# A change to a kernel

A Trainium2 kernel in Tile for eight cores. Each change is traced through the code before it is run; then its result is given, and at the end why.

## The inputs

From the reference program:

~~~python
kernel_name = 'mk_xattn_ffn_d1_seqx_r4_4d04ca'
~~~

The reference program's inputs, by name, type and shape, before any split over the cores:

~~~text
x: bfloat16 [8, 512, 256]
ctx_1024: bfloat16 [8, 512, 256]
L0_xattn_wq_w: bfloat16 [256, 256]
L0_xattn_wq_b: bfloat16 [256]
L0_xattn_wk_w: bfloat16 [256, 256]
L0_xattn_wk_b: bfloat16 [256]
L0_xattn_wv_w: bfloat16 [256, 256]
L0_xattn_wv_b: bfloat16 [256]
L0_xattn_wo_w: bfloat16 [256, 256]
L0_xattn_wo_b: bfloat16 [256]
L0_ffn_router_w: bfloat16 [8, 256]
L0_ffn_w1: bfloat16 [8, 256, 1024]
L0_ffn_w2: bfloat16 [8, 1024, 256]
~~~

## The kernel

This version passes the check below.

~~~python
import concourse.tile as tile
import concourse.bass as bass
from concourse import libnrt, mybir
F32 = mybir.dt.float32
BF = mybir.dt.bfloat16
I32 = mybir.dt.int32
U32 = mybir.dt.uint32
I16 = mybir.dt.int16
AF = mybir.ActivationFunctionType
ALU = mybir.AluOpType
AX = mybir.AxisListType
PA = libnrt.PhysicalAddress
ALL8 = ("core_a", "core_b", "hbm")
def input_shard_spec():
    return {"x": (ALL8, None, None), "ctx_1024": (ALL8, None, None)}
def kernel(tc, ins, outs):
    nc = tc.nc
    out = outs[0]
    x_d = ins["x"]
    c_d = ins["ctx_1024"]
    with (
        tc.sbuf_pool(name="const", bufs=1) as cp,
        tc.sbuf_pool(name="work", bufs=1) as wp,
        tc.psum_pool(name="ps", bufs=1) as ps,
    ):
        E = mybir.EngineType
        x_sb = cp.tile([128, 4, 256], BF, name="x_sb")
        c_sb = cp.tile([128, 4, 256], BF, name="c_sb")
        wsb = {nm: cp.tile([128, 2, 256], BF, name=nm + "_sb") for nm in ("wk", "wq", "wv", "wo")}
        def load_x(eng, dst, src, i):
            eng.dma_start(out=dst[:, 2 * i:2 * i + 2, :],
                          in_=src[0, i * 256:(i + 1) * 256, :].rearrange("(p a) d -> p a d", p=128))
        def load_w(eng, nm):
            eng.dma_start(out=wsb[nm][:], in_=ins[f"L0_xattn_{nm}_w"].rearrange("(a p) d -> p a d", p=128))
        load_x(nc.sync, x_sb, x_d, 0)
        load_x(nc.scalar, c_sb, c_d, 0)
        load_w(nc.sync, "wk")
        load_x(nc.scalar, c_sb, c_d, 1)
        load_w(nc.sync, "wq")
        nc.scalar.preload_act_table_set("natural_log_exp_and_others")
        ones = cp.tile([128, 128], BF, name="ones")
        nc.vector.memset(ones[:], 1.0)
        zeros = cp.tile([128, 512], BF, name="zeros")
        nc.vector.memset(zeros[:], 0.0)
        ident = cp.tile([128, 128], BF, name="ident")
        nc.gpsimd.affine_select(out=ident[:], in_=ones[:], pattern=[[-1, 128]], compare_op=ALU.is_equal,
                                fill=0.0, base=0, channel_multiplier=1)
        brow = cp.tile([1, 2, 256], BF, name="brow")
        bvo = cp.tile([128, 2, 256], BF, name="bvo")
        for i, nm in ((1, "wk"), (0, "wq")):
            nc.gpsimd.dma_start(out=brow[:, i, :], in_=ins[f"L0_xattn_{nm}_b"][None, :])
        load_x(nc.sync, x_sb, x_d, 1)
        load_w(nc.sync, "wv")
        load_w(nc.sync, "wo")
        for i, nm in ((2, "wv"), (3, "wo")):
            nc.sync.dma_start(out=bvo[:, i - 2, :], in_=ins[f"L0_xattn_{nm}_b"][None, :].broadcast_to([128, 256]))
        r_sb = cp.tile([8, 256], BF, name="r_sb")
        nc.sync.dma_start(out=r_sb[:], in_=ins["L0_ffn_router_w"][:, :])
        w1_sb = cp.tile([128, 8, 2, 1024], BF, name="w1_sb")
        w2_sb = cp.tile([128, 8, 8, 256], BF, name="w2_sb")
        def load_experts():
            for e in range(8):
                nc.sync.dma_start(out=w1_sb[:, e], in_=ins["L0_ffn_w1"][e].rearrange("(c p) h -> p c h", p=128))
                nc.sync.dma_start(out=w2_sb[:, e], in_=ins["L0_ffn_w2"][e].rearrange("(m p) d -> p m d", p=128))
        hm0 = cp.tile([128, 8], F32, name="hm0")
        hmask = cp.tile([128, 8], F32, name="hmask")
        nc.gpsimd.affine_select(out=hm0[:], in_=ones[:, 0:8], pattern=[[-16, 8]], compare_op=ALU.is_ge,
                                fill=0.0, base=0, channel_multiplier=1)
        nc.gpsimd.affine_select(out=hmask[:], in_=hm0[:], pattern=[[16, 8]], compare_op=ALU.is_ge,
                                fill=0.0, base=15, channel_multiplier=-1)
        epst = cp.tile([128, 1], F32, name="epst")
        nc.vector.memset(epst[:], 1e-5)
        v_aug = cp.tile([128, 4, 16, 17], BF, name="v_aug")
        nc.gpsimd.memset(v_aug[:, :, :, 16:17], 1.0)
        mone = cp.tile([128, 2], F32, name="mone")
        nc.gpsimd.memset(mone[:], -1.0)
        euler = cp.tile([128, 8], F32, name="euler")
        nc.gpsimd.memset(euler[:], 2.718281828459045)
        gatew = cp.tile([128, 8], F32, name="gatew")
        nc.gpsimd.memset(gatew[:, 0:2], 1.0)
        nc.gpsimd.memset(gatew[:, 2:8], 1e-9)
        mhalf = cp.tile([128, 2], F32, name="mhalf")
        nc.gpsimd.memset(mhalf[:], -0.5)
        triu = cp.tile([128, 128], BF, name="triu")
        nc.gpsimd.affine_select(out=triu[:], in_=ones[:], pattern=[[1, 128]], compare_op=ALU.is_gt,
                                fill=0.0, base=0, channel_multiplier=-1)
        iota0 = cp.tile([128, 512], I16, name="iota0")
        nc.gpsimd.iota(iota0[:], [[1, 512]], base=0, channel_multiplier=0, allow_small_or_imprecise_dtypes=True)
        iota8 = cp.tile([128, 8], F32, name="iota8")
        nc.gpsimd.iota(iota8[:], [[1, 8]], base=0, channel_multiplier=0, allow_small_or_imprecise_dtypes=True)
        ys = [cp.tile([128, 2, 256], BF, name=f"ys{i}") for i in range(4)]
        xsall = [cp.tile([128, 2, 768], BF, name=f"xsall{i}") for i in range(2)]
        for i in range(4):
            nc.gpsimd.memset(ys[i][:], 0.0)
        for i in range(2):
            nc.gpsimd.memset(xsall[i][:, :, 512:768], 0.0)
        def bank(shape, dt, name):
            return ps.tile(shape, dt, name=name, tag="b", bufs=3)
        def big(shape, dt, name):
            return ps.tile(shape, dt, name=name, tag="sc", bufs=2)
        def ln_stats(src):
            st = wp.tile([128, 2, 6], F32, name="st", bufs=2)
            mv = wp.tile([128, 2, 2], F32, name="mv", bufs=2)
            for a in range(2):
                nc.vector.bn_stats(out=st[:, a, :], in_=src[a])
            for a in range(2):
                nc.vector.bn_aggr(out=mv[:, a, :], in_=st[:, a, :])
            return mv
        def ln_rstd(mv, on_act, rs=None):
            if rs is None:
                rs = wp.tile([128, 2], F32, name="rs0", bufs=2)
            if on_act:
                nc.scalar.activation(rs[:], mv[:, :, 1], AF.Ln, bias=epst[:])
                nc.scalar.activation(rs[:], rs[:], AF.Exp, scale=-0.5)
            else:
                nc.vector.tensor_scalar(out=rs[:], in0=mv[:, :, 1], scalar1=1e-5, scalar2=None, op0=ALU.add)
                nc.gpsimd.tensor_tensor(out=rs[:], in0=rs[:], in1=mhalf[:], op=ALU.pow)
            return rs
        def ln_apply(src, mv, rs):
            xn = wp.tile([128, 2, 256], BF, name="xn", bufs=3)
            for a in range(2):
                nc.vector.tensor_scalar(out=xn[:, a, :], in0=src[a], scalar1=mv[:, a, 0:1], scalar2=rs[:, a:a + 1],
                                        op0=ALU.subtract, op1=ALU.mult)
            return xn
        def transpose_pair(src):
            p = bank([128, 2, 256], BF, "tpp")
            transpose_into(p, src)
            return p
        def transpose_into(p, src):
            for a in range(2):
                for c in range(2):
                    nc.tensor.transpose(p[:, c, a * 128:(a + 1) * 128], src[:, a, c * 128:(c + 1) * 128], ident[:])
        wT = {}
        def transpose_weight(nm, on_act=False):
            p = transpose_pair(wsb[nm])
            wT[nm] = cp.tile([128, 2, 256], BF, name=nm + "T")
            if on_act:
                nc.scalar.copy(wT[nm][:], p[:])
            else:
                nc.vector.tensor_copy(wT[nm][:], p[:])
        cT = cp.tile([128, 2, 512], BF, name="cT")
        kT = cp.tile([128, 2, 512], BF, name="kT")
        kz = cp.tile([128, 16, 512], BF, name="kz")
        xnT = cp.tile([128, 2, 512], BF, name="xnT")
        qT = cp.tile([128, 2, 512], BF, name="qT")
        bcol = cp.tile([128, 4], F32, name="bcol")
        rT = cp.tile([128, 2, 8], BF, name="rT")
        res = cp.tile([128, 4, 256], BF, name="res")
        def make_c(i, on_act):
            p = transpose_pair(c_sb[:, 2 * i:2 * i + 2, :])
            if on_act:
                nc.scalar.copy(cT[:, :, i * 256:(i + 1) * 256], p[:])
            else:
                nc.vector.tensor_copy(cT[:, :, i * 256:(i + 1) * 256], p[:])
        def make_bcol():
            bcp = bank([128, 4], F32, "bcp")
            for i in range(2):
                for c in range(2):
                    nc.tensor.matmul(bcp[:, 2 * i + c:2 * i + c + 1], lhsT=brow[0:1, i, c * 128:(c + 1) * 128],
                                     rhs=ones[0:1, 0:1], start=True, stop=True)
            nc.vector.tensor_copy(bcol[:], bcp[:])
        def make_k(G, on_act):
            kp = bank([128, 512], F32, "kp")
            for c in range(2):
                nc.tensor.matmul(kp[:], lhsT=wT["wk"][:, c, G * 128:(G + 1) * 128], rhs=cT[:, c, :],
                                 start=c == 0, stop=c == 1)
            if on_act:
                nc.scalar.activation(kT[:, G, :], kp[:], AF.Identity, bias=bcol[:, 2 + G:3 + G])
            else:
                nc.vector.tensor_scalar(out=kT[:, G, :], in0=kp[:], scalar1=bcol[:, 2 + G:3 + G], scalar2=None,
                                        op0=ALU.add)
        def make_kz(h):
            nc.vector.tensor_scalar(out=kz[:, h, :], in0=kT[:, h // 8, :], scalar1=hmask[:, h % 8:h % 8 + 1],
                                    scalar2=None, op0=ALU.mult)
        def q_proj(hf, Gs, on_act=False):
            for G in Gs:
                qp = bank([128, 256], F32, "qp")
                for c in range(2):
                    nc.tensor.matmul(qp[:], lhsT=wT["wq"][:, c, G * 128:(G + 1) * 128],
                                     rhs=xnT[:, c, hf * 256:(hf + 1) * 256], start=c == 0, stop=c == 1)
                if on_act:
                    nc.scalar.activation(qT[:, G, hf * 256:(hf + 1) * 256], qp[:], AF.Identity, bias=bcol[:, G:G + 1])
                else:
                    nc.vector.tensor_scalar(out=qT[:, G, hf * 256:(hf + 1) * 256], in0=qp[:],
                                            scalar1=bcol[:, G:G + 1], scalar2=None, op0=ALU.add)
        def x_src(hf):
            return [x_sb[:, 2 * hf + a, :] for a in range(2)]
        def xn_transposed(hf, xn):
            p = transpose_pair(xn)
            nc.vector.tensor_copy(xnT[:, :, hf * 256:(hf + 1) * 256], p[:])
        def make_v(a2):
            vp = bank([128, 2, 256], F32, "vp")
            for a in range(2):
                s0 = (2 * a2 + a) * 128
                for c in range(2):
                    nc.tensor.matmul(vp[:, a, :], lhsT=cT[:, c, s0:s0 + 128], rhs=wT["wv"][:, c, :],
                                     start=c == 0, stop=c == 1)
            for a in range(2):
                nc.vector.tensor_tensor(out=v_aug[:, 2 * a2 + a, :, 0:16],
                                        in0=vp[:, a, :].rearrange("p (h d) -> p h d", h=16),
                                        in1=bvo[:, 0, :].rearrange("p (h d) -> p h d", h=16), op=ALU.add)
        def make_rT():
            rTp = bank([128, 2, 8], BF, "rTp")
            for c in range(2):
                nc.tensor.transpose(rTp[:, c, :], r_sb[:, c * 128:(c + 1) * 128], ident[0:8, 0:8])
            nc.vector.tensor_copy(rT[:], rTp[:])
        scs, pts, avs, ats, rds = {}, {}, {}, {}, {}
        def qk(u):
            hf, h = divmod(u, 16)
            sc = big([128, 4, 256], F32, "sc")
            for st in range(4):
                nc.tensor.matmul(sc[:, st, :], lhsT=kz[:, h, st * 128:(st + 1) * 128],
                                 rhs=qT[:, h // 8, hf * 256:(hf + 1) * 256], start=True, stop=True)
            scs[u] = sc
        def ex(u):
            pt = wp.tile([128, 4, 256], BF, name="pt", bufs=5)
            nc.scalar.activation(pt[:], scs.pop(u)[:], AF.Exp, scale=0.25)
            pts[u] = pt
        def av(u):
            hf, h = divmod(u, 16)
            G, j = divmod(h, 8)
            if j == 0:
                avs[hf, G] = ps.tile([128, 2, 8, 17], F32, name="av", bufs=1)
                if G == 0:
                    ats[hf] = wp.tile([128, 2, 256], BF, name="at", bufs=2)
                    rds[hf] = wp.tile([128, 2, 2, 8, 1], F32, name="rd", bufs=2)
            o = avs[hf, G]
            pt = pts.pop(u)
            for a in range(2):
                for st in range(4):
                    nc.tensor.matmul(o[:, a, j, :], lhsT=pt[:, st, a * 128:(a + 1) * 128],
                                     rhs=v_aug[:, st, h, :], start=st == 0, stop=st == 3)
            if j == 7:
                rd = rds[hf][:, G]
                nc.vector.reciprocal(rd, o[:, :, :, 16:17])
                nc.vector.tensor_tensor(
                    out=ats[hf][:, :, G * 128:(G + 1) * 128].rearrange("p a (h d) -> p a h d", h=8),
                    in0=o[:, :, :, 0:16], in1=rd.broadcast_to([128, 2, 8, 16]), op=ALU.mult)
        bad = {}
        def check_rows(hf, r):
            rd = rds[hf][:].rearrange("p g a h o -> p (g a h o)")
            cl = wp.tile([128, 32], F32, name="cl", bufs=2)
            ok = wp.tile([128, 32], BF, name="ok", bufs=2)
            nc.vector.tensor_scalar(out=cl[:], in0=rd, scalar1=1e-30, scalar2=1e25, op0=ALU.max, op1=ALU.min)
            nc.vector.tensor_tensor(out=ok[:], in0=cl[:], in1=rd, op=ALU.is_equal)
            yield
            cnt = bank([128, 32], F32, "cnt")
            nc.tensor.matmul(cnt[:], lhsT=ones[:], rhs=ok[:], start=True, stop=True)
            tot = wp.tile([1, 1], F32, name="tot", bufs=2)
            nc.vector.reduce_sum(out=tot[:], in_=cnt[0:1, :], axis=AX.X)
            toti = wp.tile([1, 1], I32, name="toti", bufs=2)
            nc.vector.tensor_scalar(out=toti[:], in0=tot[:], scalar1=-1.0, scalar2=4096.0, op0=ALU.mult, op1=ALU.add)
            yield
            bad[hf] = nc.values_load(toti[0:1, 0:1], min_val=0, max_val=4096,
                                     skip_runtime_bounds_check_because="a count of 4096 zeros and ones")
            yield
            with tc.If(bad[hf] != 0, label=f"guard{hf}"):
                one = ps.tile([128, 512], F32, name="av", bufs=1) if hf else bank([128, 512], F32, "one")
                safe_attention(hf, one)
                redo = project(hf, r, one)
                if hf:
                    step(redo)
                else:
                    drain(redo)
            yield
        def safe_attention(hf, sc):
            tp = sc[:].bitcast(BF)[:, 0:512].rearrange("p (s t) -> p s t", s=4)
            with tc.For_i(0, 8) as j:
                for G in range(2):
                    for a in range(2):
                        nc.tensor.matmul(sc[:], lhsT=qT[:, G, hf * 256 + a * 128:hf * 256 + (a + 1) * 128],
                                         rhs=kz[:, bass.ds(j + 8 * G, 1), :].rearrange("p o s -> p (o s)"),
                                         start=True, stop=True)
                        mx = wp.tile([128, 1], F32, name="gmx")
                        nc.vector.reduce_max(out=mx[:], in_=sc[:], axis=AX.X)
                        sh = wp.tile([128, 512], F32, name="gsh")
                        nc.vector.tensor_scalar(out=sh[:], in0=sc[:], scalar1=mx[:], scalar2=0.25,
                                                op0=ALU.subtract, op1=ALU.mult)
                        prt = wp.tile([128, 2, 512], BF, name="gpr")
                        pr = prt[:, 0, :]
                        nc.gpsimd.tensor_tensor(out=pr, in0=euler[:, 0:1].broadcast_to([128, 512]), in1=sh[:],
                                                op=ALU.pow)
                        for st in range(4):
                            nc.tensor.transpose(tp[:, st, :], pr[:, st * 128:(st + 1) * 128], ident[:])
                        pt = prt[:, 1, :].rearrange("p (s t) -> p s t", s=4)
                        nc.vector.tensor_copy(pt, tp)
                        for st in range(4):
                            nc.tensor.matmul(sc[:, 0:17], lhsT=pt[:, st, :],
                                             rhs=v_aug[:, st, bass.ds(j + 8 * G, 1), :].rearrange("p o d -> p (o d)"),
                                             start=st == 0, stop=st == 3)
                        rd = wp.tile([128, 1], F32, name="grd")
                        nc.vector.reciprocal(rd[:], sc[:, 16:17])
                        nc.vector.tensor_scalar(out=ats[hf][:, a, bass.ds(j * 16 + G * 128, 16)], in0=sc[:, 0:16],
                                                scalar1=rd[:], scalar2=None, op0=ALU.mult)
        def project(hf, r, one=None):
            if "x2" not in r:
                r.update(aT=wp.tile([128, 2, 256], BF, name="aT", bufs=2),
                         x2=wp.tile([128, 2, 256], F32, name="x2", bufs=2),
                         st=wp.tile([128, 2, 6], F32, name="st", bufs=2),
                         mv=wp.tile([128, 2, 2], F32, name="mv", bufs=2),
                         rs=wp.tile([128, 2], F32, name="rs", bufs=2))
            aT, x2, st, mv, rs = (r[k] for k in ("aT", "x2", "st", "mv", "rs"))
            for a in range(2 if one is None or hf == 0 else 0):
                nc.gpsimd.tensor_tensor(out=x2[:, a, :], in0=x_sb[:, 2 * hf + a, :], in1=bvo[:, 1, :], op=ALU.add)
            if one is None:
                p = transpose_pair(ats[hf])
                nc.vector.tensor_copy(aT[:], p[:])
            else:
                p = one[:].bitcast(BF)[:, 0:512].rearrange("p (c t) -> p c t", c=2)
                transpose_into(p, ats[hf])
                nc.vector.tensor_copy(aT[:], p)
            yield
            if one is None:
                op = [bank([128, 256], F32, "op")[:] for _ in range(2)]
            else:
                op = [one[:, a * 256:(a + 1) * 256] for a in range(2)]
            for a in range(2):
                for G in range(2):
                    nc.tensor.matmul(op[a], lhsT=aT[:, G, a * 128:(a + 1) * 128], rhs=wT["wo"][:, G, :],
                                     start=G == 0, stop=G == 1)
                nc.vector.tensor_tensor(out=x2[:, a, :], in0=op[a], in1=x2[:, a, :], op=ALU.add)
                nc.vector.bn_stats(out=st[:, a, :], in_=x2[:, a, :])
                if a:
                    for b in range(2):
                        nc.vector.bn_aggr(out=mv[:, b, :], in_=st[:, b, :])
                    ln_rstd(mv, False, rs)
                yield
        def chain(hf, r):
            yield from project(hf, r)
            mv, rs = r["mv"], r["rs"]
            src = [r["x2"][:, a, :] for a in range(2)]
            xn = ln_apply(src, mv, rs)
            yield
            p2 = transpose_pair(xn)
            xT = wp.tile([128, 2, 256], BF, name="xT", bufs=2)
            nc.vector.tensor_copy(xT[:], p2[:])
            yield
            lp = bank([128, 2, 8], F32, "lp")
            for a in range(2):
                for c in range(2):
                    nc.tensor.matmul(lp[:, a, :], lhsT=xT[:, c, a * 128:(a + 1) * 128], rhs=rT[:, c, :],
                                     start=c == 0, stop=c == 1)
            top = wp.tile([128, 2, 8], F32, name="top", bufs=2)
            idx = wp.tile([128, 2, 8, 1], U32, name="idx", bufs=2)
            for a in range(2):
                nc.vector.max(out=top[:, a, :], in_=lp[:, a, :])
            for a in range(2):
                nc.vector.max_index(out=idx[:, a, :, 0], in_max=top[:, a, :], in_values=lp[:, a, :])
            cmp = wp.tile([128, 2, 2, 2, 8], F32, name="cmp", bufs=2)
            for q, o in ((0, ALU.is_equal), (1, ALU.is_gt)):
                nc.vector.tensor_tensor(out=cmp[:, q], in0=iota8[:, None, None, :].broadcast_to([128, 2, 2, 8]),
                                        in1=idx[:, :, 0:2, :].broadcast_to([128, 2, 2, 8]), op=o)
            mk = wp.tile([128, 2, 2, 8], BF, name="mk", bufs=2)
            cv = cmp[:].rearrange("p q a k e -> p (q a) k e")
            nc.vector.tensor_tensor(out=mk[:].rearrange("p q a e -> p (q a) e"), in0=cv[:, :, 0, :], in1=cv[:, :, 1, :],
                                    op=ALU.add)
            dl = wp.tile([128, 2, 8], F32, name="dl", bufs=2)
            nc.vector.tensor_tensor(out=dl[:], in0=top[:], in1=top[:, :, 0:1].broadcast_to([128, 2, 8]), op=ALU.subtract)
            yield
            pp = bank([128, 4, 1, 8], F32, "pp")
            for i, terms in enumerate((
                ((triu, 0, 0), (ones, 1, 0), (ones, 1, 1)),
                ((ones, 0, 0), (triu, 0, 1), (ones, 1, 0), (ones, 1, 1)),
                ((ones, 0, 0), (ones, 0, 1)),
                ((ones, 1, 0), (ones, 1, 1)),
            )):
                for j, (w, q, a) in enumerate(terms):
                    nc.tensor.matmul(pp[:, i, 0, :], lhsT=w[:], rhs=mk[:, q, a, :], start=j == 0,
                                     stop=j == len(terms) - 1)
            gk = wp.tile([128, 2, 2, 8], F32, name="gk", bufs=2)
            nc.vector.tensor_tensor(out=gk[:], in0=cmp[:, 0], in1=pp[:, 0:2].broadcast_to([128, 2, 2, 8]), op=ALU.mult)
            ni = wp.tile([1, 8], I32, name="ni", bufs=2)
            nc.vector.tensor_scalar(out=ni[:], in0=pp[0:1, 2, 0, :], scalar1=1.0, scalar2=256.0, op0=ALU.max, op1=ALU.min)
            gp = wp.tile([128, 4], F32, name="gp", bufs=2)
            nc.vector.reduce_sum(out=gp[:], in_=gk[:].rearrange("p a k e -> p (a k) e"), axis=AX.X)
            ofi = wp.tile([1, 8], I32, name="ofi", bufs=2)
            nc.vector.tensor_scalar(out=ofi[:], in0=pp[0:1, 3, 0, :], scalar1=512.0, scalar2=None, op0=ALU.min)
            r.update(ni=ni, ofi=ofi, gp=gp, dl=dl)
            d0 = wp.tile([128, 2, 512], BF, name="d0", bufs=2)
            dis = wp.tile([128, 2, 512], BF, name="dis", bufs=2)
            r.update(d0=d0, dis=dis)
            for a in range(2):
                nc.vector.tensor_scalar(out=d0[:, a, :], in0=iota0[:], scalar1=gp[:, 2 * a:2 * a + 1], scalar2=None,
                                        op0=ALU.is_equal)
                nc.vector.tensor_scalar(out=dis[:, a, :], in0=iota0[:], scalar1=gp[:, 2 * a + 1:2 * a + 2],
                                        scalar2=None, op0=ALU.is_equal)
                nc.vector.tensor_tensor(out=dis[:, a, :], in0=dis[:, a, :], in1=d0[:, a, :], op=ALU.add)
                yield
            for c in range(2):
                xg = bank([128, 512], F32, "xg")
                for a in range(2):
                    nc.tensor.matmul(xg[:], lhsT=xn[:, a, c * 128:(c + 1) * 128], rhs=dis[:, a, :],
                                     start=a == 0, stop=a == 1)
                if c and hf:
                    nc.scalar.copy(xsall[hf][:, c, 0:512], xg[:])
                else:
                    nc.vector.tensor_copy(xsall[hf][:, c, 0:512], xg[:])
                yield
        def combine_matrix(hf, r):
            P = nc.gpsimd
            dl = r["dl"]
            if hf == 0:
                es = r["es"]
            else:
                es = wp.tile([128, 2, 8], F32, name="es", bufs=2)
                th = wp.tile([128, 2, 8], F32, name="th")
                td = wp.tile([128, 2, 8], F32, name="td")
                nc.scalar.activation(th[:], dl[:], AF.Tanh, scale=0.5)
                nc.vector.tensor_scalar(out=td[:], in0=th[:], scalar1=-1.0, scalar2=1.0, op0=ALU.mult, op1=ALU.add)
                nc.vector.reciprocal(td[:], td[:])
                nc.vector.scalar_tensor_tensor(out=es[:], in0=th[:], scalar=1.0, in1=td[:], op0=ALU.add, op1=ALU.mult)
            ew = wp.tile([128, 2, 8], F32, name="ew", bufs=2)
            P.tensor_tensor(out=ew[:], in0=es[:], in1=gatew[:, None, :].broadcast_to([128, 2, 8]), op=ALU.mult)
            h = 4
            while h:
                P.tensor_tensor(out=ew[:, :, 0:h], in0=ew[:, :, 0:h], in1=ew[:, :, h:2 * h], op=ALU.add)
                h //= 2
            zi = wp.tile([128, 2, 1], F32, name="zi", bufs=2)
            P.tensor_tensor(out=zi[:], in0=ew[:, :, 0:1], in1=mone[:].unsqueeze(2), op=ALU.pow)
            cw = wp.tile([128, 2, 2], F32, name="cw", bufs=2)
            P.tensor_tensor(out=cw[:], in0=es[:, :, 0:2], in1=zi[:].broadcast_to([128, 2, 2]), op=ALU.mult)
            cb = wp.tile([128, 2, 2], BF, name="cb", bufs=2)
            P.tensor_tensor(out=cb[:, :, 0], in0=cw[:, :, 0], in1=cw[:, :, 1], op=ALU.subtract)
            P.tensor_copy(cb[:, :, 1], cw[:, :, 1])
            yield
            gt = ps.tile([128, 4], F32, name="gt", tag="av", bufs=1)
            for b in range(4):
                for a in range(2):
                    for k, oh in enumerate(("d0", "dis")):
                        nc.tensor.matmul(gt[:, b:b + 1], lhsT=r[oh][:, a, b * 128:(b + 1) * 128], rhs=cb[:, a, k:k + 1],
                                         start=a + k == 0, stop=a + k == 2)
            gs = wp.tile([128, 4], F32, name="gs", bufs=2)
            nc.vector.tensor_copy(gs[:], gt[:])
            yield
            S = wp.tile([128, 4, 256], BF, name="S", bufs=2)
            r["S"] = S
            for b2 in range(2):
                sp = bank([128, 2, 256], BF, "sp")
                for b in range(2):
                    for a in range(2):
                        nc.tensor.transpose(sp[:, b, a * 128:(a + 1) * 128],
                                            r["dis"][:, a, (2 * b2 + b) * 128:(2 * b2 + b + 1) * 128], ident[:])
                for b in range(2):
                    g = gs[:, 2 * b2 + b:2 * b2 + b + 1]
                    if b2:
                        nc.scalar.activation(S[:, 2 * b2 + b, :], sp[:, b, :], AF.Identity, scale=g)
                    else:
                        nc.vector.tensor_scalar(out=S[:, b, :], in0=sp[:, b, :], scalar1=g, scalar2=None, op0=ALU.mult)
                yield
        def loads(eng, ap, lo, hi):
            _, vals = nc.values_load_multi_w_load_instructions(
                ap, engines=[eng.engine], min_val=lo, max_val=hi,
                skip_runtime_bounds_check_because="counts are clamped and offsets are partial sums of 512 one-hots")
            return vals
        shapes = {}
        def prep(hf, r, eng):
            n = loads(eng, r["ni"][0:1, 0:8], 1, 256)
            p = {nc.tensor: [], nc.scalar: [(256, 4)], nc.vector: [(256, 2)]}[eng]
            regs = [eng.shape_register(hf * 8 + e) for e in range(8)]
            for q in range(2):
                eng.move_shape(regs[4 * q:4 * q + 4], [[(1, n[e])] + p for e in range(4 * q, 4 * q + 4)])
            shapes[hf, eng] = regs
            if eng is nc.scalar and hf == 0:
                regs = [eng.shape_register(16 + e) for e in range(8)]
                for q in range(2):
                    eng.move_shape(regs[4 * q:4 * q + 4], [[(1, n[e]), (256, 2)] for e in range(4 * q, 4 * q + 4)])
                shapes["y"] = regs
        offs = {}
        def prep_off(hf, r, eng):
            offs[hf, eng] = loads(eng, r["ofi"][0:1, 0:8], 0, 512)
        fs = {}
        def f_x(hf, e):
            xs = wp.tile([128, 2, 256], BF, name="xs", bufs=4)
            nc.vector.tensor_copy(xs[:], xsall[hf][:, :, bass.ds(offs[hf, nc.vector][e], 256)])
            fs["x", hf, e] = xs
        def f_w1(hf, e, q):
            P, A = shapes[hf, nc.tensor][e], shapes[hf, nc.scalar][e]
            xs = fs["x", hf, e]
            if q == 0:
                fs["h", hf, e] = wp.tile([128, 8, 256], BF, name="hT", bufs=3)
            hT = fs["h", hf, e]
            hp = big([128, 4, 256], F32, "hp")
            for m in range(4):
                for c in range(2):
                    k = (4 * q + m) * 128
                    nc.tensor.matmul(hp[:, m, :].shape_from_register(P), lhsT=w1_sb[:, e, c, k:k + 128],
                                     rhs=xs[:, c, :].shape_from_register(P), start=c == 0, stop=c == 1)
            nc.scalar.activation(hT[:, 4 * q:4 * q + 4, :].shape_from_register(A), hp[:].shape_from_register(A), AF.Gelu)
        def f_w2(hf, e, ycat, copier):
            P = shapes[hf, nc.tensor][e]
            hT = fs["h", hf, e]
            yp = bank([128, 2, 256], F32, "yp")
            for c in range(2):
                for m in range(8):
                    nc.tensor.matmul(yp[:, c, :].shape_from_register(P), lhsT=w2_sb[:, e, m, c * 128:(c + 1) * 128],
                                     rhs=hT[:, m, :].shape_from_register(P), start=m == 0, stop=m == 7)
            ysb = ys[e % 4]
            if hf == 0:
                V = shapes["y"][e]
                nc.scalar.activation(ysb[:].shape_from_register(V), yp[:].shape_from_register(V), AF.Identity)
            else:
                V = shapes[hf, nc.vector][e]
                nc.vector.tensor_copy(ysb[:].shape_from_register(V), yp[:].shape_from_register(V))
            copier.tensor_copy(ycat[:, :, bass.ds(offs[hf, copier][e], 256)], ysb[:])
        def f_end(hf, r, ycat):
            y = wp.tile([128, 4, 256], BF, name="y", bufs=2)
            for b2 in range(2):
                tp = bank([128, 2, 256], BF, "tp")
                for b in range(2):
                    for c in range(2):
                        bb = 2 * b2 + b
                        nc.tensor.transpose(tp[:, b, c * 128:(c + 1) * 128], ycat[:, c, bb * 128:(bb + 1) * 128], ident[:])
                if b2:
                    nc.scalar.copy(y[:, 2 * b2:2 * b2 + 2, :], tp[:])
                else:
                    nc.vector.tensor_copy(y[:, 0:2, :], tp[:])
            yield
            fo = [bank([128, 256], F32, "fo") for _ in range(2)]
            for b2 in range(2):
                for a in range(2):
                    for b in range(2 * b2, 2 * b2 + 2):
                        nc.tensor.matmul(fo[a][:], lhsT=r["S"][:, b, a * 128:(a + 1) * 128], rhs=y[:, b, :],
                                         start=b == 0, stop=b == 3)
            for a in range(2):
                nc.vector.tensor_tensor(out=res[:, 2 * hf + a, :], in0=fo[a][:], in1=r["x2"][:, a, :], op=ALU.add)
                yield
        def step(g):
            if g is not None:
                next(g, None)
        def drain(g):
            for _ in g:
                pass
        every = cp.tile([128, 8, 4, 256], BF, name="every")
        rank = nc.sync.partition_id()
        rank2 = nc.partition_id()
        exch = {}
        def send(hf):
            if "cc" not in exch:
                exch["ctx"] = tc.collective(replica_groups=[list(range(8))], shared_outs=[every[:]], sems=8)
                exch["cc"] = exch["ctx"].__enter__()
            cc = exch["cc"]
            cols = slice(2 * hf, 2 * hf + 2)
            for arm in tc.SwitchCoreId([E.Pool]):
                phys = int(arm) % 128
                chip = phys - phys % 8
                log = {p: libnrt.physical_to_logical_core_id(p, arm.node_id_4) for p in range(chip, chip + 8)}
                me = log[phys] % 8
                root = [p for p in log if log[p] == log[phys] - me][0]
                if me == 0:
                    n = {log[p] % 8: libnrt.get_dma_mask_from_physical(p, root).bit_count() for p in log if p != root}
                    if hf == 0:
                        cc.wait_entry_barrier(synchronizes=[])
                        cc.wait_inc(cc.sems[0], sum(n.values()), acquire=[every[:, 1:8, cols, :]])
                    else:
                        for r in range(1, 8):
                            cc.wait_inc(cc.sems[r], n[r], acquire=[every[:, r, cols, :]])
                else:
                    pa = PA.from_phys(root, node_id=arm.node_id_4)
                    cc.remote_dma(every[:, me, cols, :], res[:, cols, :], remote_sem=cc.sems[me if hf else 0],
                                  pid=pa.pnc, routing_id=pa.rid,
                                  dma_engine_mask=libnrt.get_dma_mask_from_physical(phys, root))
            def store(eng, r):
                src = every[:, r, cols, :] if r else res[:, cols, :]
                eng.dma_start(out=out[r, hf * 256:(hf + 1) * 256].rearrange("(p a) d -> p a d", p=128), in_=src)
            if hf == 0:
                with tc.If(rank == 0):
                    for r in range(8):
                        store(nc.sync, r)
            else:
                with tc.If(rank2 == 0):
                    for r in range(8):
                        store((nc.scalar, nc.sync, nc.gpsimd)[r % 3], r)
        def finish_exchange():
            exch["ctx"].__exit__(None, None, None)
        with tc.manual_schedule(engines={E.PE, E.Activation, E.DVE}):
            warm = bank([128, 512], F32, "warm")
            for _ in range(5):
                nc.tensor.matmul(warm[:], lhsT=ones[:], rhs=zeros[:], start=True, stop=True)
            mv = ln_stats(x_src(0))
            make_c(0, False)
            transpose_weight("wk")
            rs = ln_rstd(mv, True)
            xn = ln_apply(x_src(0), mv, rs)
            make_c(1, True)
            make_bcol()
            transpose_weight("wq", True)
            xn_transposed(0, xn)
            make_k(0, True)
            q_proj(0, [0], True)
            make_kz(0)
            make_kz(1)
            make_kz(2)
            qk(0)
            transpose_weight("wv")
            make_kz(3)
            qk(1)
            make_v(0)
            load_experts()
            r0, r1 = {}, {}
            c0 = chain(0, r0)
            g0, g1 = check_rows(0, r0), check_rows(1, r1)
            sc0, sm0 = (lambda: step(c0)), (lambda: step(m0))
            sg0, sg1 = (lambda: step(g0)), (lambda: step(g1))
            def gate0():
                r0["es"] = wp.tile([128, 2, 8], F32, name="es", bufs=2)
                nc.scalar.activation(r0["es"][:], r0["dl"][:], AF.Exp)
            m0 = combine_matrix(0, r0)
            ln = {}
            def ln_a():
                ln["mv"] = ln_stats(x_src(1))
                ln["rs"] = ln_rstd(ln["mv"], False)
            def ln_b():
                ln["xn"] = ln_apply(x_src(1), ln["mv"], ln["rs"])
            todo = {
                1: [lambda: make_v(1)],
                2: [lambda: make_k(1, False)],
                4: [lambda: q_proj(0, [1])],
                6: [ln_a],
                8: [ln_b],
                9: [lambda: xn_transposed(1, ln["xn"])],
                10: [lambda: q_proj(1, [0])],
                11: [lambda: q_proj(1, [1])],
                12: [lambda: transpose_weight("wo")],
                13: [make_rT],
                15: [sg0],
                16: [sc0],
                16.5: [sg0],
                17: [sc0],
                18: [sc0],
                20: [sg0],
                21: [sg0, sc0],
                22: [sc0],
                23: [sc0],
                25: [sc0, sc0, lambda: prep_off(0, r0, nc.gpsimd)],
                27: [lambda: prep_off(0, r0, nc.vector), lambda: gate0()],
                28: [sm0],
                29.5: [sc0],
                30.5: [lambda: prep(0, r0, nc.tensor)],
                31.5: [sc0, lambda: f_x(0, 0)],
                31: [lambda: prep(0, r0, nc.scalar)],
            }
            pend = []
            for u in range(32):
                if u + 2 < 32:
                    qk(u + 2)
                ex(u)
                for f in todo.get(u + 0.5, []):
                    f()
                pend.append(u)
                if u >= 3:
                    for _ in range(2):
                        if pend:
                            av(pend.pop(0))
                if u + 4 < 16:
                    make_kz(u + 4)
                for f in todo.get(u, []):
                    f()
            while pend:
                av(pend.pop(0))
            sg1()
            f_x(0, 1)
            ycat = [wp.tile([128, 2, 768], BF, name="ycat", bufs=2) for _ in range(2)]
            def experts(hf, side, copier):
                def at(*key):
                    for f in side.get(key, []):
                        f()
                f_w1(hf, 0, 0)
                f_w1(hf, 0, 1)
                if hf:
                    f_x(hf, 4)
                at("w1", 0)
                for e in range(8):
                    if e + 1 < 8:
                        f_w1(hf, e + 1, 0)
                        at("mid", e + 1)
                        f_w1(hf, e + 1, 1)
                        at("w1", e + 1)
                    f_w2(hf, e, ycat[hf], copier(e))
                    at("w2", e)
                    if 0 < e < 4:
                        f_x(hf, e + 4)
            c1 = chain(1, r1)
            m1 = combine_matrix(1, r1)
            e0 = f_end(0, r0, ycat[0])
            s1, sm0, sm1 = (lambda: step(c1)), (lambda: step(m0)), (lambda: step(m1))
            experts(0, {
                ("w1", 0): [sg1, s1],
                ("w1", 1): [sg1, sg1, lambda: f_x(0, 2), lambda: f_x(0, 3), s1, s1],
                ("w1", 2): [lambda: f_x(0, 4), sm0, sm0],
                ("w2", 1): [s1],
                ("mid", 3): [s1],
                ("w2", 2): [s1, sm0],
                ("w2", 3): [s1, s1],
                ("w2", 5): [s1, s1, lambda: prep_off(1, r1, nc.vector), lambda: prep(1, r1, nc.scalar)],
                ("w1", 7): [lambda: f_x(1, 0), lambda: prep(1, r1, nc.tensor)],
                ("w2", 6): [lambda: f_x(1, 1), lambda: f_x(1, 2), lambda: prep(1, r1, nc.vector)],
                ("w2", 7): [lambda: f_x(1, 3), sm1],
            }, lambda e: nc.gpsimd)
            drain(c1)
            prep_off(1, r1, nc.gpsimd)
            se0 = lambda: step(e0)
            experts(1, {
                ("w2", 1): [se0],
                ("w2", 2): [se0, se0, se0, lambda: send(0)],
                ("w2", 3): [sm1],
                ("w2", 4): [sm1],
                ("w2", 5): [sm1, lambda: drain(m1)],
            }, lambda e: nc.vector if e > 5 else nc.gpsimd)
            drain(f_end(1, r1, ycat[1]))
            send(1)
            finish_exchange()
~~~

## The check

Each version is built for the chip and then run in the instruction-level simulator with its race detector on. The run must end, and the outputs must be finite and agree with the reference within bounds. A version can fail by a data race, a semaphore race, a deadlock, NaN or inf, wrong values, a read of memory that it has not written, or a refusal by the build. The simulator fills memory that was never written with NaN and refuses most reads of bytes that still belong to an earlier tile. Tile gives a tile its slot at its first write; tiles of one tag take their slots in the order in which the code first writes them, while other ready work may be reordered; a deadlock over slots is found when the kernel is built. The race detector takes semaphore waits and drains, with what follows from them, as order. Queue order serves between TensorE's matmuls and transposes, except in the row-tile case below; on another engine it does not order a compute instruction's write after an earlier compute instruction's read, whatever the distance. It also counts as data races, when nothing orders them, two engines on one PSUM bank and 32-partition quadrant, reads included; two matmuls from different row tiles of one tiling mode into one bank and quadrant; and two Pool instructions in which different Q7 cores both read or both write the same 16 partitions, the cores being counted from each operand's start partition. A wait on an engine's compute instruction covers its earlier compute instructions. Most reads of SBUF or PSUM bytes last written under another tensor's name are refused, padding included.

## Change 1, to the kernel above

~~~diff
--- before.py
+++ after.py
@@ -489,6 +489,18 @@
         def f_w2(hf, e, ycat, copier):
             P = shapes[hf, nc.tensor][e]
             hT = fs["h", hf, e]
+            if hf and e == 7:
+                for c, eng in ((0, nc.vector), (1, nc.scalar)):
+                    yp = bank([128, 256], F32, "yp")
+                    for m in range(8):
+                        nc.tensor.matmul(yp[:].shape_from_register(P), lhsT=w2_sb[:, e, m, c * 128:(c + 1) * 128],
+                                         rhs=hT[:, m, :].shape_from_register(P), start=m == 0, stop=m == 7)
+                    dst = ycat[:, c, bass.ds(offs[hf, eng][e], 256)]
+                    if c:
+                        nc.scalar.copy(dst, yp[:])
+                    else:
+                        nc.vector.tensor_copy(dst, yp[:])
+                return
             yp = bank([128, 2, 256], F32, "yp")
             for c in range(2):
                 for m in range(8):
@@ -504,16 +516,16 @@
             copier.tensor_copy(ycat[:, :, bass.ds(offs[hf, copier][e], 256)], ysb[:])
         def f_end(hf, r, ycat):
             y = wp.tile([128, 4, 256], BF, name="y", bufs=2)
+            tps = []
             for b2 in range(2):
                 tp = bank([128, 2, 256], BF, "tp")
-                for b in range(2):
-                    for c in range(2):
-                        bb = 2 * b2 + b
-                        nc.tensor.transpose(tp[:, b, c * 128:(c + 1) * 128], ycat[:, c, bb * 128:(bb + 1) * 128], ident[:])
-                if b2:
-                    nc.scalar.copy(y[:, 2 * b2:2 * b2 + 2, :], tp[:])
-                else:
-                    nc.vector.tensor_copy(y[:, 0:2, :], tp[:])
+                tps.append(tp)
+            for c in range(2):
+                for bb in range(4):
+                    nc.tensor.transpose(tps[bb // 2][:, bb % 2, c * 128:(c + 1) * 128],
+                                        ycat[:, c, bb * 128:(bb + 1) * 128], ident[:])
+            nc.vector.tensor_copy(y[:, 0:2, :], tps[0][:])
+            nc.scalar.copy(y[:, 2:4, :], tps[1][:])
             yield
             fo = [bank([128, 256], F32, "fo") for _ in range(2)]
             for b2 in range(2):
@@ -700,7 +712,7 @@
             prep_off(1, r1, nc.gpsimd)
             se0 = lambda: step(e0)
             experts(1, {
-                ("w2", 1): [se0],
+                ("w2", 1): [se0, lambda: prep_off(1, r1, nc.scalar)],
                 ("w2", 2): [se0, se0, se0, lambda: send(0)],
                 ("w2", 3): [sm1],
                 ("w2", 4): [sm1],
~~~

### Trace

1. The hunks.
 - `f_w2`: a new branch for `hf and e == 7`. It takes two `yp` tiles `[128, 256]` F32 (1024 bytes per partition) under tag "b" (3 slots), one per `c`, and eight matmuls each. Two whole-tile copies follow, on Vector (c=0) and Scalar (c=1), straight into `ycat[:, c, off:off+256]`. Staging through `ys[3]` is dropped for this expert.
 - `f_end`: both `tp` tiles are taken first. Sixteen transposes run with `c` outermost, then the Vector and Scalar copies.
 - `("w2", 1)` of the second `experts` call: `prep_off(1, r1, nc.scalar)` is added.

2. Offsets: does `offs[1, nc.scalar]` exist before use? `prep_off` reads `r["ofi"]`, which `chain` wrote before its last yields; `drain(c1)` precedes the second `experts`. The new load is traced at `("w2", 1)`, and the first use is at e=7. `offs[1, nc.vector]` was set at `("w2", 5)` of the first call. Both keys are present, with values 0..512.

3. Bounds of the destination: off is at most 512 and the width is 256, so the last column touched is below 768, the width of `ycat`. Operand shapes are `[128, 256]` on both sides. Vector and Scalar may both read PSUM and write SBUF, so these operands are legal.

4. Order on `ycat`: expert 6 copies 256 columns from off6 by `nc.vector` (`e > 5`), and those columns overlap expert 7's. For c=0 the writers are both Vector; for c=1 Scalar writes after Vector. Is the Scalar write ordered? Both accesses go through Tile's record of the `ycat` tile, which inserts the write-after-write wait. Experts 0 to 5 on Pool are covered in the same way.

5. PSUM extents of `yp`. The matmul writes `yp[:].shape_from_register(P)`, and `P` is `shapes[1, nc.tensor][7]`. In `prep`, the Tensor entry has `p = []`, so the shape is `[(1, n[7])]`: only columns 0..n[7]-1 are written. `n[7]` is the clamped count in `ni`, between 1 and 256. There are 256 tokens with two picks each, 512 picks over 8 experts, so a count near 64 is typical. Only if all 256 tokens picked expert 7 would it be 256.

6. What did the replaced copy read? `nc.vector.tensor_copy(ysb[:].shape_from_register(V), yp[:].shape_from_register(V))`, where V is `[(1, n), (256, 2)]`: only the written columns of each half. The whole-width read of 256 was of `ysb` in SBUF, which `nc.gpsimd.memset(ys[i][:], 0.0)` had filled. So the unwritten columns never left PSUM.

7. What does the new copy read? `nc.vector.tensor_copy(dst, yp[:])` and `nc.scalar.copy(dst, yp[:])` carry no shape register. Each reads 256 columns, 1024 bytes per partition. With n[7]=64, columns 64..255, bytes 256..1023, are read without a write by this `yp`. Does anything else write them under that name? The branch holds only the eight matmuls of that `c`, all with the same `P`. No memset exists, and with `start=m == 0` the first matmul clears written-bits over the bank but writes no data outside its columns, which is how the Trainium skill's PSUM page describes `first_mm`.

8. Whose bytes are there? Tag "b" allocations near the end of the second call, with `sm1` at `("w2", 3)`, `("w2", 4)`, `("w2", 5)`: the gt step uses "av"; then yp(4), sp(b2=0), yp(5), sp(b2=1), yp(6), yp(7,c=0), yp(7,c=1). In rotation over three slots, yp(7,c=0) lands on yp(5)'s bank and yp(7,c=1) on the bank of sp(b2=1). `sp` is `[128, 2, 256]` BF, 1024 bytes, wholly filled by transposes. So the Scalar copy's bytes past column n[7] were last written as `sp`. The Vector copy's tail was last written under the earlier yp(5) tile, or by something older beyond that tile's own count. Another slot choice changes only which earlier tile it is.

9. Would the tail do harm as a value? Expert 7 is last, so off7 + n[7] = 512 when no count was clamped up, and the tail lands at `ycat` columns 512 and above. `f_end` reads `bb * 128` up to 512. The numbers would therefore be discarded; the values are not the problem, the read itself is.

10. `f_end`: two `tp` tiles are live together, and three slots exist, so no slot cycle arises. Each `tp` has its four `[128, 128]` blocks written: b = bb % 2, c = 0, 1. The copies then read complete tiles and `y` is filled in full. The `fo` tiles come after the yield, when the `tp` readers release their banks. These BF transposes to distinct regions of one bank never accumulate, so their order is free.

11. Slots in the new branch: two `yp` tiles in a row with three slots, each released by its copy; no wait needs a later instruction. `hf == 0` and e < 7 keep the old path.

12. Weighing: the only fault is in steps 5 to 8, and it occurs on every schedule, since the count of expert 7 is a data value below 256 in any ordinary draw. The forecast is a refused read of PSUM bytes past the expert's count, still holding an earlier tile's data, met at the first of the two expert-7 copies.

Verdict before the run: it reads memory that it has not written, or goes out of bounds (chance of passing: 6 in 100).

### Result

The version read memory that it had not written, or went out of bounds.

~~~text
concourse.bass_interp.WorkerFailure: Worker process crashed during simulation: 6 (exit code 1)
Worker 6 raised RuntimeError: Attempt to read data for psum tensor yp_2885 (id: 134) accessed memory that's potentially conflicting with
- sp_2828 (line 98, id: 129)
~~~

## Trying a fix

Step 7 found it. On worker 6, `yp_2885` (id 134) is an expert-7 `yp`, read 256 columns wide beyond its `n[7]` written ones; `sp_2828` (id 129) is the earlier tile of step 8. Every column must be written under `yp` first; a zero matmul does it on TensorE.

~~~diff
--- before.py
+++ after.py
@@ -493,4 +493,5 @@
                 for c, eng in ((0, nc.vector), (1, nc.scalar)):
                     yp = bank([128, 256], F32, "yp")
+                    nc.tensor.matmul(yp[:], lhsT=ones[:], rhs=zeros[:, 0:256], start=True, stop=True)
                     for m in range(8):
                         nc.tensor.matmul(yp[:].shape_from_register(P), lhsT=w2_sb[:, e, m, c * 128:(c + 1) * 128],
~~~

The zero product writes all 256 columns of both `yp` tiles; the group that follows overwrites the first n[7] through `start=m == 0`, leaving finite zeros in the tail, which lands at `ycat` column 512 and above. Both writes are TensorE's, in queue order, and no slot or space is added. The remaining risk is a second fault in the Scalar write to `ycat` or in the reordered `f_end`, which the stopped run may have hidden; neither looks likely. Chance of passing: 90 in 100.

The patched version passed the check.

The pass confirms that full-width `yp` tiles remove the refused read; the patched version was not run on a chip. The tail now holds zeros of its own tile, and all of the change is kept at the price of one more matmul per `c`. The patch only quiets the check: `f_end` never reads the columns in which the tail lands, so the outputs on a chip would be the same without the zero matmul. "Every column must be written" is too strong: a copy only n[7] columns wide would also do.

## Why change 1 failed

The rule comes from the check: most reads of bytes last written under another tensor's name are refused, and this copy's was. Before the change, the copy out of PSUM was narrowed by `V`, and the 256-wide copy read `ys`, which had been zeroed at the start.

Only the checker objects. Off plus count reaches at least 512, so the stale tail lands in `ycat` columns that `f_end` never transposes. The Trainium skill's PSUM page says that bytes which a matmul does not write keep their old data and stay readable.

The trace in hindsight. Steps 5 to 8 decided it. Step 9 rightly found the discarded tail harmless. Step 1's "Sixteen transposes" is a miscount that changes nothing here: two values of `c` by four of `bb` make eight.

Step 12's "met at the first of the two expert-7 copies" is likely false. If the ids count PSUM tensors, then after `sp` come two `hp`, expert 6's `yp` and the two new `yp`, so 134 is the tile for `c` = 1, the Scalar copy's. Why the Vector copy was not reported first is not shown. Step 8's slot rotation was a guess, and the `sp` name supports it.

The message left the offset, `ycat` order and `f_end` doubts open; the patched version keeps those lines and passes.

To carry over. When a change drops a zeroed staging buffer and copies PSUM directly, compare the copy's width with the columns that register-shaped matmuls write. A column beyond them that nothing else has written under this tile's name still belongs to the bank's earlier tile, or was never written.
